# A change to a kernel

A Trainium2 kernel in raw Bass. Each change is traced through the code before it is run; then its result is given, and at the end why.

## The inputs

The reference program's inputs, by name, type and shape:

~~~text
L0_attn_hidden_states: float32 [4, 256, 512]
L0_attn_Wq: float32 [512, 512]
L0_attn_Wk: float32 [128, 512]
L0_attn_Wv: float32 [128, 512]
L0_attn_Wo: float32 [512, 512]
L0_ffn_w_gate: float32 [8, 170, 64]
L0_ffn_w_up: float32 [8, 170, 64]
L0_ffn_w_down: float32 [8, 64, 170]
L1_attn_Wq: float32 [512, 512]
L1_attn_Wk: float32 [512, 512]
L1_attn_Wv: float32 [512, 512]
L1_attn_Wo: float32 [512, 512]
L1_ffn_qweight: int32 [64, 512]
L1_ffn_qzeros: int32 [4, 64]
L1_ffn_scales: float16 [4, 512]
L1_ffn_g_idx: int32 [512]
L1_ffn_bias: float16 [512]
L2_attn_Wq: float32 [512, 512]
L2_attn_Wk: float32 [512, 128]
L2_attn_Wv: float32 [512, 128]
L2_attn_Wo: float32 [512, 512]
L2_ffn_w1: float32 [1792, 512]
L2_ffn_w1_scale: float32 [14, 4]
L2_ffn_w3: float32 [1792, 512]
L2_ffn_w3_scale: float32 [14, 4]
L2_ffn_w2: float32 [512, 1792]
L2_ffn_w2_scale: float32 [4, 14]
L3_attn_Wq: float32 [512, 512]
L3_attn_Wk: float32 [512, 128]
L3_attn_Wv: float32 [512, 128]
L3_attn_Wo: float32 [512, 512]
L3_ffn_U1: float32 [512, 128]
L3_ffn_V1: float32 [128, 2752]
L3_ffn_U2: float32 [1376, 128]
L3_ffn_V2: float32 [128, 512]
L3_ffn_b1: float32 [2752]
L3_ffn_b2: float32 [512]
~~~

## The kernel

This version passes the check below. Parts that the changes do not touch are left out, as marked.

~~~python
from contextlib import ExitStack
import concourse.bass as bass
import numpy as np
from concourse import mybir
F32 = mybir.dt.float32
F32R = mybir.dt.float32r
BF16 = mybir.dt.bfloat16
F16 = mybir.dt.float16
I32 = mybir.dt.int32
ALU = mybir.AluOpType
ACT = mybir.ActivationFunctionType
AX = mybir.AxisListType
P = 128
D = 512
KC = D // P
SEQS, SEQ = 4, 256
TILES = SEQS * SEQ // P
HEADS, HD = 32, 16
UNITS = 2 * SEQS
RUN = 2 * UNITS
UH = 16
GROUPS = UH // 4
LEAD = GROUPS + 1
LAYERS = 4
GQA = [True, False, True, True]
CAUSAL = [True, False, True, True]
ROPE = [True, False, True, True]
ROPE_BASE = {0: 10000.0, 2: 500000.0, 3: 10000.0}
EPS = 1e-5
SPLIT = 16
# ... lines 31 to 37 stand in the diff
HC2 = 14
HC3 = 11
INTER3 = 1376
OCT = 8
HBUFS = {0: 4, 2: 4, 3: 5}
W2BUFS = 4
HIDDEN_CHUNKS = {0: HC0, 2: HC2, 3: HC3}
LAG = {0: 3, 2: 1, 3: 2}
LATE_ROWS = {6: (4, 5), 8: (6, 7)}
def octonion_table():
    s = np.zeros((8, 8, 8), np.float32)
    s[0, 0, 0] = 1.0
    for i in range(1, 8):
        s[0, i, i] = 1.0
# ... lines 52 to 120 left out
        self.sem = ctx.enter_context(nc.semaphore(name))
        self.per_layer = per_layer
    def at(self, layer, n):
        return self.sem, sum(self.per_layer[:layer]) + n
class Banks:
    def __init__(self, nc, ctx):
        self.ps = ctx.enter_context(nc.psum_tensor("bank", [P, 8, 512], F32))
# ... lines 128 to 130 left out
        self.where = {}
        self.holder = [None] * 8
    def claim(self, key, bank, n=1):
        earlier = [self.emptied(k) for k in dict.fromkeys(self.holder[bank:bank + n]) if k is not None]
        self.where[key] = (bank, self.uses[bank], n)
# ... lines 136 to 138 left out
    def tensor(self, key):
        bank, _, n = self.where[key]
        return self.ps[:, bank, :] if n == 1 else self.ps[:, bank:bank + n, :]
    def filled(self, key):
        bank, use, _ = self.where[key]
        return self.full[bank], use + 1
    def emptied(self, key):
        bank, use, _ = self.where[key]
        return self.free[bank], use + 1
    def fills(self, key):
        return self.full[self.where[key][0]]
    def empties(self, key):
        return self.free[self.where[key][0]]
def program(nc, a, out):
    ctx = ExitStack()
    with ctx:
# ... lines 155 to 159 left out
        def place(name, shape, dt, at=None):
            size = 2 if dt in (BF16, F16) else 4
            n = size
            for s in shape[1:]:
                n *= s
            n = (n + 31) // 32 * 32
            off = top[0] if at is None else at[0]
            t = nc.alloc_sbuf_tensor_at(name, shape, dt, offset=off)
            if at is None:
                top[0] += n
            else:
                at[0] += n
            names[name] = (off, n)
            return t
        def place_both(name, shape, at=None):
            whole = place(f"{name}_whole", shape, F32, at)
            return whole, nc.alloc_sbuf_tensor_at(name, shape, F32R, offset=names[f"{name}_whole"][0])
        x = place("x", [P, TILES, D], F32)
        gate = place("gate", [P, TILES, D], F32)
# ... lines 179 to 186 stand in the diff
        moments = place("moments", [P, TILES, 2], F32)
        vareps = place("vareps", [P, TILES], F32)
        minus_half = place("minus_half", [P, TILES], F32)
        rstd = place("rstd", [P, TILES], F32)
        xT_hi = place("xT_hi", [P, KC, TILES * P], F32R)
        xT_whole = nc.alloc_sbuf_tensor_at("xT_whole", [P, KC, TILES * P], F32, offset=names["xT_hi"][0])
        xT_lo = place("xT_lo", [P, KC, TILES * P], F32R)
        from_xT_hi, from_xT_lo = names["xT_hi"][0], names["xT_lo"][0]
        QKV_BYTES = 2 * KC * 768 * 4
        WA = top[0]
        top[0] += QKV_BYTES
        WP = top[0]
        top[0] += 2 * KC * D * 4
        R = top[0]
# ... lines 201 to 219 left out
        at = [WA]
        Wqkv1 = [place(f"Wqkv1_{hh}", [P, KC, 768], F32, at) for hh in range(2)]
        of_run = {}
        def attention_set(l, where, probs1):
            w = AttentionBuffers()
            kh = 4 if GQA[l] else UH
            w.kn = kh // 2
            w.vh = kh + 1 if GQA[l] else UH
            def put(kind, shape, dt, step=None, n=2):
                if (l // 2, kind, str(shape), dt) not in of_run:
                    at = [R + where[kind]]
                    ts = of_run[l // 2, kind, str(shape), dt] = []
                    for i in range(n):
                        ts.append(place(f"{kind}{l}_{i}", shape, dt, at))
                        if step:
                            at[0] = R + where[kind] + (i + 1) * step
                return of_run[l // 2, kind, str(shape), dt]
            w.qstack = put("qstack", [P, UH, 64], F32R)
            w.kstack = put("kstack", [P, w.kn, 2, 64], F32R)
            w.qk = put("qk", [P, UH + kh, HD], F32)
            if ROPE[l]:
                w.rc = put("rope_cos", [P, UH + kh, HD], F32)
                w.rs = put("rope_sin", [P, UH + kh, HD], F32)
                w.qkr = w.rc
            w.qT = put("qT", [P, UH // 2, SEQ], F32R, where["qT_step"])
            w.kT = put("kT", [P, where["kT_slots"], SEQ], F32R, where["qT_step"])
            w.key_step = where["kT_slots"] // w.kn
            w.Vflat = put("V", [P, 2 * where["V_heads"] * CELL + 32 - CELL], F32, where["V_step"], 4)
            w.V = [vf[:, 0:2 * w.vh * CELL].rearrange("p (t h c) -> p t h c", t=2, h=w.vh) for vf in w.Vflat]
            at = [R + where["probs"]]
# ... lines 250 to 255 left out
            w.negmax = put("negmax", [P, 2, UH], F32)
            w.negmaxT = put("negmaxT", [UH, SEQ], F32R)
# ... lines 258 to 260 left out
        first = {"qstack": WP - R, "kstack": WP - R + 8192, "rope_cos": WP - R + 10240, "rope_sin": WP - R + 12800,
                 "qT": 0, "kT": 8192, "qT_step": 16384, "kT_slots": UH // 2, "scaled": 32768, "pvT": 34816, "recip": 82560, "ring": 53248,
                 "pv": 65536, "V": 67712, "V_step": 2624, "V_heads": UH, "qk": 78208, "negmax": 82304,
                 "negmaxT": 82624, "probs": 84672}
        second = {"qT": 61440, "kT": 69632, "qT_step": -61440, "kT_slots": 2, "pv": 71680, "probs": 12288, "ring": 24576,
                  "qstack": 73728, "kstack": 81920, "rope_cos": 83968, "rope_sin": 86528, "qk": 89088,
                  "V": 91648, "V_step": 864, "V_heads": 5, "scaled": 95104, "pvT": 97152, "recip": 99456, "negmax": 99200, "negmaxT": 99520}
        after_first = 101056
        A = [attention_set(0, first, 0), attention_set(1, first, 0), attention_set(2, second, P), attention_set(3, second, P)]
        ctx_whole, ctx_lo, ctx_hi = [], [], []
        for r, where in enumerate((first, second)):
            at = [R + where["ring"]]
# ... lines 273 to 286 left out
        silu, h_hi, h_whole, h_lo = {}, {}, {}, {}
        for l, at_silu, at_h in ((0, hidden_from, [hidden_from + 4096 * (i + 1) for i in range(HBUFS[0])]),
                                 (2, WA, [WA + 4096, WA + 8192, R + second["ring"], R + second["ring"] + 4096]),
                                 (3, R + second["kstack"], [R + second["kstack"] + 4096, R + second["qstack"],
                                                            R + second["qstack"] + 4096, R + second["qT"],
                                                            R + second["qT"] + 4096])):
            silu[l], h_hi[l], h_whole[l], h_lo[l] = hidden_places(l, [at_silu], at_h)
        at = [R]
        W0_whole, W0 = zip(place_both("Wgate0", [P, KC, HC0 * P], at), place_both("Wup0", [P, KC, HC0 * P], at),
                           place_both("Wdown0", [P, HC0, D], at))
        absum = place("absum", [P, 3], F32, at)
        tscale = place("tscale", [P, 3], F32, at)
        tinv = place("tinv", [P, 3], F32, at)
        rounder = place("rounder", [P, 1], F32, at)
# ... lines 301 to 308 stand in the diff
                    for m in range(2)]
        at = [from_xT_lo]
        W1n = place("W1n", [P, KC, D], I32, at)
        W1f = nc.alloc_sbuf_tensor_at("W1f", [P, KC, D], F32, offset=from_xT_lo)
        W1 = nc.alloc_sbuf_tensor_at("W1", [P, KC, D], F32R, offset=from_xT_lo)
        x1_hi = [place(f"x1_hi{i}", [P, KC, P], F32R, at) for i in range(2)]
        x1_lo = [place(f"x1_lo{i}", [P, KC, P], F32R, at) for i in range(2)]
        assert at[0] == from_xT_lo + 16384
        at = [from_xT_lo + 8192]
        W1q = place("W1q", [P, D], I32, at)
        gidx = place("gidx", [4, D], I32, at)
        zn = place("zn", [4, 64, 8], I32, at)
        from_zq = at[0]
        zq = place("zq", [4, 64], I32, at)
# ... lines 323 to 328 left out
        at = [from_zq]
        W1h = [place(f"W1h{i}", [P, D], F16, at) for i in range(2)]
        assert at[0] == from_xT_lo + 16384
        at = [R + after_first]
# ... lines 333 to 335 left out
        at = [names["ctxT0_hi"][0]]
        tanh1 = [place(f"tanh1_{i}", [P, D], F32, at) for i in range(2)]
        at = [R + 102496]
# ... lines 339 to 350 left out
        at = [WB]
# ... lines 352 to 362 left out
        at = [R + 10240]
        PT_lo.append(place("PT_lo1", [P, 512], F32R, at))
        at = [R]
# ... lines 366 to 369 left out
        at = [from_xT_hi]
# ... lines 371 to 373 left out
        at = [from_xT_lo]
# ... lines 375 to 381 left out
        x_in = [sem(f"x_loaded{i}") for i in range(SEQS)]
        ident_in = sem("identity_loaded")
        signs_in = sem("signs_loaded")
        const_in = sem("constants_loaded")
        qkv_in = [[sem(f"wqkv_loaded{l}_{i}") for i in range(2)] for l in range(LAYERS)]
        wo_in = sem("wo_loaded")
        ffn_in = [sem(f"ffn_weights_loaded{i}") for i in range(3)]
        ffn1_in = sem("ffn1_weights_loaded")
        bias1_in = sem("bias1_loaded")
        ffn3_in = [sem("ffn3_low_rank_loaded"), sem("ffn3_wide_loaded"), sem("bias2_loaded")]
        scales2_in = sem("block_scales_loaded")
        w2_in = [sem(f"ffn2_chunk_loaded{i}") for i in range(W2BUFS)]
        m_rows = [sem(f"max_rows_placed{i}") for i in range(2)]
        out_done = sem("output_stored")
# ... lines 396 to 402 stand in the diff
        ln_rstd = mark("row_rstd", [SEQS] * 4)
        xn_ready = mark("rows_normalised", [TILES] * 4)
        xT_high = mark("xT_high", [TILES, 0, TILES, TILES])
        pieces0, need_gate_up, need_down, after_step = ternary_pieces()
        gate_summed = mark("gate_weights_abs_summed", [1, 0, 0, 0])
        abs_summed = mark("weights_abs_summed", [2, 0, 0, 0])
        inverse_mean = mark("inverse_mean", [3, 0, 0, 0])
        tern_rounded = mark("ternary_rounded", [2 + HC0, 0, 0, 0])
        tern_clipped = mark("ternary_clipped", [2 + HC0, 0, 0, 0])
        padding_set = mark("padding_set", [2, 0, 0, 0])
        tern_ready = mark("ternary_ready", [len(pieces0), 0, 0, 0])
        deq = mark("dequant_steps", [0, 12 + 2 * KC, 0, 0])
        deq_done = mark("dequantised", [0, KC, 0, 0])
        w_scaled = mark("weights_scaled", [0, 0, 2 * HC2, 0])
# ... lines 417 to 428 left out
        b1_halved = mark("b1_halved", [0, 0, 0, 1])
        gate_formed = mark("gate_formed", [0, 0, 0, CHUNKS3_EARLY])
        bias_set = mark("bias2_parts", [0, 0, 0, 3])
        wqkv_high = mark("wqkv_high", [KC, 0, KC, KC])
        wo_high = mark("wo_high", [KC, 0, KC, KC])
        wqkv_low = mark("wqkv_low", [KC, 0, KC, KC])
        wo_low = mark("wo_low", [KC, 0, KC, KC])
        ctx_scaled = mark("context_scaled", [4 * SEQS] * 4)
        values_turned = mark("weighed_values_turned", [4 * SEQS] * 4)
        ctx_turned = mark("context_turned", [4 * SEQS] * 4)
        ctx_high = mark("context_high", [4 * SEQS, 0, 4 * SEQS, 4 * SEQS])
        ctx_low = mark("context_low", [4 * SEQS, 0, 4 * SEQS, 4 * SEQS])
        rope_part = mark("rope_parts", [32, 0, 32, 32])
        rope_done = mark("rope_done", [16, 0, 16, 16])
# ... lines 443 to 449 stand in the diff
        x_done = mark("x_updated", [TILES] * 4)
        def chunk_used(l, e):
            n, j = divmod(e, HIDDEN_CHUNKS[l])
            if j == HIDDEN_CHUNKS[l] - 1:
                return B.filled(("out", l, 4 * n + 3) if l != 3 else ("low2", n))
            return h_used.at(l, n * (HIDDEN_CHUNKS[l] - 1) + j + 1)
        def ternary_source(i):
            return compact0[i][:] if i < 2 else W0_whole[2][:, i - 2, :].rearrange("p (k o) -> p k o", k=OCT)
        def wqkv_piece(l, p):
            return [W[l][p // 2][:, 2 * (p % 2):2 * (p % 2) + 2, :] for W in (Wqkv_hi, Wqkv_whole, Wqkv_lo)]
        def wo_piece(l, c):
            return [W[l // 2][:, c] for W in (Wo_hi, Wo_whole, Wo_lo)]
        def earlier(l, u):
            if u > 0:
# ... lines 464 to 472 left out
        def _(pe):
            mm = nc.tensor.matmul
# ... lines 475 to 493 left out
            def half_chunk(l, e, which, bank):
# ... lines 495 to 530 left out
                for c, (lh, rh) in enumerate(terms):
# ... lines 532 to 534 left out
                    ins = mm(ps[:], lh, rh, start=(c == 0), stop=(c == len(terms) - 1))
                ins.then_inc(B.fills(key), 1)
            def down(l, e, tiles=range(4)):
# ... lines 538 to 548 left out
                for t in tiles if l != 3 else range(1):
# ... lines 550 to 564 left out
                    for c, (lh, rh) in enumerate(terms):
                        ins = mm(B.tensor(key), lh, rh, start=(j == 0 and c == 0), stop=(j == C - 1 and c == len(terms) - 1))
# ... lines 567 to 570 left out
            def weight_sum(m):
# ... lines 572 to 574 left out
                mm(ps[:, 0:1], ones[:], absum[:, m:m + 1], start=True, stop=True).then_inc(B.fills(key), 1)
            def low_rank_in(n):
# ... lines 577 to 582 left out
                for c in range(KC):
                    terms = [(W3_hi["U1"], xT_hi), (W3_hi["U1"], xT_lo), (W3_lo["U1"], xT_hi)]
                    for k, (w, xs) in enumerate(terms):
                        ins = mm(ps[:], w[:, c, :], xs[:, c, tok], start=(c == 0 and k == 0), stop=(c == KC - 1 and k == 2))
                ins.then_inc(B.fills(key), 1)
            def low_rank_out(n):
# ... lines 589 to 593 left out
                for t in range(4 * n, 4 * n + 4):
# ... lines 595 to 602 left out
                    mm(ps[:], zh, W3_hi["V2"][:], start=False, stop=False)
                    mm(ps[:], zh, W3_lo["V2"][:], start=False, stop=False)
                    mm(ps[:], zl, W3_hi["V2"][:], start=False, stop=True).then_inc(B.fills(key), 1)
            def output_bias(t, bank):
# ... lines 607 to 609 left out
                mm(ps[:], ones_row[:], b2_hi[:], start=True, stop=False)
                mm(ps[:], ones_row[:], b2_lo[:], start=False, stop=False)
            def group_values(c):
                if c == 0:
                    pe.wait_ge(*deq.at(1, 12))
                for which, src in ((0, zf), (1, sf)):
                    key = ("group", c, which)
                    ps = claim(key, which)
                    mm(ps[:], onehot[:, c * P:(c + 1) * P], src[:], start=True, stop=True).then_inc(B.fills(key), 1)
            def tile1(t, bank):
                key = ("out", 1, t)
                ps = claim(key, bank)
                if t == 0:
                    pe.wait_ge(*deq_done.at(1, KC))
                    pe.wait_ge(bias1_in, 16)
                pe.wait_ge(*x1_low.at(1, t + 1))
                for c in range(KC):
                    mm(ps[:], x1_hi[t % 2][:, c, :], W1[:, c, :], start=(c == 0), stop=False)
                    mm(ps[:], x1_lo[t % 2][:, c, :], W1[:, c, :], start=False, stop=False)
                mm(ps[:], ones16[:], bias1[:], start=False, stop=True).then_inc(B.fills(key), 1)
            def project(l, u, tau, bank, between=None):
                t, hh = 2 * (u // 2) + tau, u % 2
                if u < 2 and tau == 0:
                    if GQA[l]:
                        pe.wait_ge(*wqkv_low.at(l, 2 * u + 2))
# ... lines 635 to 641 stand in the diff
                    ps = claim(key, bank + (key[0] == "v"))
                    terms = []
                    for c in range(KC):
                        tok = slice(t * P, (t + 1) * P)
                        if GQA[l]:
                            wh, wl = Wqkv_hi[l][hh][:, c, :], Wqkv_lo[l][hh][:, c, :]
                            xh, xl = xT_hi[:, c, tok], xT_lo[:, c, tok]
                            terms += [(xh, wh), (xh, wl), (xl, wh)]
                        else:
                            terms += [(xT_whole[:, c, tok], Wqkv1[hh][:, c, c0:c0 + width])]
                    for c, (lh, rh) in enumerate(terms):
                        if between is not None and c == len(terms) // 2:
                            between()
                        ins = mm(ps[:, 0:width], lh, rh, start=(c == 0), stop=(c == len(terms) - 1))
                    ins.then_inc(B.fills(key), 1)
            def turn_stacks(l, u, half):
                turn_queries(l, u, half, QKV_BANK)
                turn_keys(l, u, half, *KEYS_BANKS[GQA[l]])
            def turn_queries(l, u, half, bank):
                for tau in range(2):
                    i = 2 * u + tau
                    pe.wait_ge(*pads.at(l, PADS[l]))
                    pe.wait_ge(*stack_hi.at(l, HI * (i + 1)))
                    pe.wait_ge(*stack_lo.at(l, 2 * (i + 1)))
                    key = ("qT", l, u, tau, half)
                    ps = claim(key, bank + tau)
                    for p in range(4):
                        ins = nc.tensor.transpose(ps[:, p * P:(p + 1) * P].bitcast(F32R),
                                                  A[l].qstack[tau][:, 8 * half + 2 * p:8 * half + 2 * p + 2, :]
                                                  .rearrange("p h s -> p (h s)"), ident_r[:])
                    ins.then_inc(B.fills(key), 1)
            def turn_keys(l, u, half, bank, banks=1):
                n = A[l].kn // 2
                key = ("kT", l, u, half)
# ... lines 676 to 679 left out
                for tau in range(2):
                    for p in range(n):
                        ins = nc.tensor.transpose(ps[:, tau, p * P:(p + 1) * P].bitcast(F32R),
                                                  A[l].kstack[tau][:, n * half + p, :, :].rearrange("p h s -> p (h s)"),
                                                  ident_r[:])
                ins.then_inc(B.fills(key), 1)
            def scores_rows(r, G, qb, banks=None):
# ... lines 687 to 689 left out
                    for tau in range(2):
                        pe.wait_ge(*B.emptied(("qT", l, u, tau, g // 2)))
                    pe.wait_ge(*B.emptied(("kT", l, u, g // 2)))
                nk = (qb + 1) * P if CAUSAL[l] else SEQ
                key = ("S", l, u, g, qb)
                ps = claim(key, *(banks or ROWS[qb]))
                for pl in range(2):
                    for par in range(2):
                        half = slice(64 * par, 64 * par + 64)
                        ins = mm(ps[:, par, pl * nk:(pl + 1) * nk], A[l].qT[u % 2][half, 2 * g + pl, qb * P:(qb + 1) * P],
                                 A[l].kT[u % 2][half, key_slot(l, g, pl), 0:nk], start=(pl == 0),
                                 stop=(pl == 1 and not CAUSAL[l]))
                if CAUSAL[l]:
# ... lines 703 to 711 stand in the diff
                ps = claim(key, MAX_BANK[GQA[l]] if bank is None else bank)
                pe.wait_ge(*B.emptied(("S", l, u, GROUPS - 1, 1)))
                for qb in range(2):
                    ins = nc.tensor.transpose(ps[0:UH, qb * P:(qb + 1) * P], A[l].negmax[u % 2][:, qb, :], ident[:])
                ins.then_inc(B.fills(key), 1)
            def scores_cols(l, u, g, kb):
                if g == 0 and kb == 1:
                    pe.wait_ge(m_rows[u % 2], 32 * (4 * l + u // 2 + 1))
                q0 = kb * P if CAUSAL[l] else 0
                nq = SEQ - q0
                key = ("ST", l, u, g, kb)
                if not GQA[l] and kb == 1:
                    halves = [claim(key + (par,), COLS[kb][0] + par) for par in range(2)]
                    for pl in range(2):
                        for par in range(2):
                            r = slice(64 * par, 64 * par + 64)
                            ins = mm(halves[par][:, pl * nq:(pl + 1) * nq], A[l].kT[u % 2][r, key_slot(l, g, pl), kb * P:(kb + 1) * P],
                                     A[l].qT[u % 2][r, 2 * g + pl, q0:SEQ], start=True, stop=True)
                            if pl == 1:
                                ins.then_inc(B.fills(key + (par,)), 1)
                    return
                ps = claim(key, *COLS[kb])
                for pairs in ((0, 2),) if GQA[l] else ((0, 1), (1, 2)):
                    n = pairs[1] - pairs[0]
                    for par in range(2):
                        r = slice(64 * par, 64 * par + 64)
                        ins = mm(ps[:, par, pairs[0] * nq:pairs[1] * nq].rearrange("p (h q) -> p h q", h=n),
# ... lines 739 to 741 left out
            def weigh_values(r, G, slot):
# ... lines 743 to 746 left out
                if CAUSAL[l]:
# ... lines 748 to 752 left out
                for kb in range(2):
                    q0 = kb * P if CAUSAL[l] else 0
                    for i in range(4):
                        kv = 2 * (i // 2) + g // 2 if GQA[l] else 8 * (i // 2) + 2 * g + i % 2
                        ins = mm(ps[32 * i:32 * i + 32, q0:SEQ], A[l].Vflat[u % 4][:, (kb * A[l].vh + kv) * CELL:(kb * A[l].vh + kv) * CELL + 32],
# ... lines 758 to 760 left out
            def project_out(l, b, tau, bank):
# ... lines 762 to 779 left out
                for c, (lh, rh) in enumerate(terms):
                    ins = mm(ps[:], lh, rh, start=(c == 0), stop=(c == len(terms) - 1))
# ... lines 782 to 954 left out
        def _(act):
            copy = ACT.Copy
            def empty(key, dst, src, func=copy, **kw):
                act.wait_ge(*B.filled(key))
                return nc.scalar.activation(dst, src, func, **kw)
# ... lines 960 to 1021 left out
            def out_tile(l, t):
# ... lines 1023 to 1030 left out
                if l == 3:
                    dst = silu3[t % 2][:]
                    if t >= 2:
                        act.wait_ge(*gated.at(l, t - 1))
                else:
                    dst = gate[:, t, :]
                nc.scalar.activation(dst, B.tensor(key), ACT.Silu, **kw).then_inc(B.empties(key), 1)
# ... lines 1038 to 1057 left out
            def low_rank_high(key, dst):
                act.wait_ge(*B.filled(key))
                nc.scalar.activation(dst, B.tensor(key), copy).then_inc(pz_high.sem, 1)
# ... lines 1061 to 1180 left out
            def stack_high(l, u, tau):
# ... lines 1182 to 1188 left out
                qs = A[l].qstack[tau][:]
                ks = A[l].kstack[tau][:].rearrange("p n h s -> p (n h) s")
                n = 2 * A[l].kn
# ... lines 1192 to 1194 left out
                dst = qs[:, :, 0:48].rearrange("p h (s d) -> p h s d", d=SPLIT)[:, :, 0:3:2, :]
                nc.scalar.activation(dst, src[:, 0:UH, :].unsqueeze(2).to_broadcast([P, UH, 2, HD]), copy).then_inc(stack_hi.sem, 1)
                nc.scalar.activation(ks[:, :, 0:32].rearrange("p n (s d) -> p n s d", d=SPLIT),
                                     src[:, UH:UH + n, :].unsqueeze(2).to_broadcast([P, n, 2, HD]), copy).then_inc(stack_hi.sem, 1)
            def take_stacks(l, u, half):
                for tau in range(2):
                    key = ("qT", l, u, tau, half)
                    act.wait_ge(*B.filled(key))
                    nc.scalar.activation(A[l].qT[u % 2][:, 4 * half:4 * half + 4, tau * P:(tau + 1) * P],
                                         B.tensor(key).rearrange("p (a t) -> p a t", a=4), copy).then_inc(B.empties(key), 1)
            def take_key_stacks(l, u, half):
                if GQA[l]:
                    key = ("kT", l, u, half)
                    act.wait_ge(*B.filled(key))
                    nc.scalar.activation(A[l].kT[u % 2][:, A[l].key_step * half, :], B.tensor(key)[:, 0:SEQ],
                                         copy).then_inc(B.empties(key), 1)
            def exponentials(r, G, kb):
# ... lines 1212 to 1215 left out
                q0 = kb * P if CAUSAL[l] else 0
                nq = SEQ - q0
                key = ("ST", l, u, g, kb)
                if not GQA[l] and kb == 1:
                    for par in range(2):
                        half = key + (par,)
                        act.wait_ge(*B.filled(half))
                        nc.scalar.activation(A[l].probs[gi % 2][kb][:, 2 * par:2 * par + 2, :],
                                             B.tensor(half).rearrange("p (h q) -> p h q", h=2),
                                             ACT.Exp, scale=0.25).then_inc(B.empties(half), 1)
# ... lines 1226 to 1292 left out
            nc.scalar.activation(ident_r[:], ident[:], copy).then_inc(mask_set.sem, 1)
# ... lines 1294 to 1306 left out
        def _(dve):
# ... lines 1308 to 1331 left out
            def scale_rows(l, b):
                dve.wait_ge(*ln_rstd.at(l, b + 1))
                for t in (2 * b, 2 * b + 1):
                    dst, src = xn[t][:], x[:, t, :]
                    if l == 1:
                        dst = xn[t][:].rearrange("p (s r) -> p r s", s=8)
                        src = x[:, t, :].rearrange("p (r s) -> p r s", s=8)
                    v.tensor_scalar(dst, src, moments[:, t, 0:1], rstd[:, t:t + 1], ALU.subtract,
# ... lines 1340 to 1364 left out
            def ternary(i0, i1):
# ... lines 1366 to 1368 left out
                for m, k in pieces0[i0:i1]:
                    dve.wait_ge(*tern_clipped.at(0, m + 1 if m < 2 else 3 + k))
                    if m == 2:
                        w = ternary_source(2 + k)
                        v.scalar_tensor_tensor(W0[2][:, k, :].rearrange("p (k o) -> p k o", k=OCT), w, ROUND,
                                               sign_hid[:, k, :].unsqueeze(2).to_broadcast(list(w.shape)),
                                               ALU.subtract, ALU.mult).then_inc(tern_ready.sem, 1)
                        continue
                    for c in range(KC):
                        j = 2 * (c ^ k)
                        dst = W0[m][:, c, 2 * k * WIDTH0:(2 * k + 2) * WIDTH0].rearrange("p (k o) -> p k o", k=2)
                        ins = v.scalar_tensor_tensor(dst, compact0[m][:, j:j + 2, :], ROUND,
                                                     sign_in[:, c, 2 * k:2 * k + 2].unsqueeze(2).to_broadcast([P, 2, WIDTH0]),
                                                     ALU.subtract, ALU.mult)
                    ins.then_inc(tern_ready.sem, 1)
            def unpack(part):
                def words(c):
                    for half in range(2):
                        r = slice(64 * half, 64 * half + 64)
                        v.tensor_scalar(W1n[r, c, :], W1q[r, :], 4 * (2 * c + half), 15,
# ... lines 1389 to 1405 left out
            def dequantise(c):
                kz, ks = ("group", c, 0), ("group", c, 1)
# ... lines 1408 to 1411 left out
                dve.wait_ge(*B.filled(ks))
                if c >= 2:
                    dve.wait_ge(*deq_done.at(1, c - 1))
                v.tensor_tensor(W1h[c % 2][:], W1f[:, c, :], B.tensor(ks)[:], ALU.mult).then_inc(B.empties(ks), 1)
                dve.wait_ge(*B.emptied(ks))
# ... lines 1417 to 1421 left out
            def scale_weights(e):
# ... lines 1423 to 1426 left out
                v.tensor_tensor(w, w, s2[:, e % HC2, :].unsqueeze(2).to_broadcast([P, 3 * KC, P]),
# ... lines 1428 to 1475 left out
            def low_rank_low(i, key, high, dst):
                dve.wait_ge(*pz_high.at(3, i + 1))
                v.tensor_tensor(dst, B.tensor(key), high.bitcast(F32), ALU.subtract).then_inc(B.empties(key), 1)
# ... lines 1479 to 1490 left out
                dve.wait_ge(*wqkv_high.at(l, p + 1))
                v.tensor_tensor(lo, whole, hi.bitcast(F32), ALU.subtract).then_inc(wqkv_low.sem, 1)
            def ffn0():
                dve.wait_ge(signs_in, 32)
                first_pieces()
                ternary(2, after_step[1])
                for e in range(2 * HC0):
                    if e == 1:
                        weight_sum(2)
                        weight_mean(2)
                    if e + 2 in LATE_ROWS:
                        row_statistics(0, LATE_ROWS[e + 2][0] // 2)
                    if e + 1 in LATE_ROWS:
# ... lines 1504 to 1511 stand in the diff
                    for t in LATE_ROWS.get(e, ()):
                        transposed_low(0, t)
                    if HC0 < e <= HC0 + 4:
                        wqkv_low_part(0, e - HC0 - 1)
                    if e == 2 * HC0 - 4:
                        rope(0, 0, 0)
                    if e == 2 * HC0 - 3:
                        rope(0, 0, 1)
                    if e == 2 * HC0 - 2:
                        rope(0, 1, 0)
                rope(0, 1, 1)
                for half in range(2):
                    take_key_stacks(0, 0, half)
# ... lines 1525 to 1612 left out
            def rope(l, u, tau):
# ... lines 1614 to 1621 left out
                v.tensor_tensor(tc[:], src[:, 0:20, :], cosT[l][:, tau, :].unsqueeze(1).to_broadcast([P, 20, HD]),
                                ALU.mult).then_inc(rope_part.sem, 1)
                halves = [P, 20, 2, HD // 2]
                v.tensor_tensor(ts[:].rearrange("p h (e d) -> p h e d", e=2),
                                src[:, 0:20, :].rearrange("p h (e d) -> p h e d", e=2)[:, :, ::-1, :],
                                sinT[l][:, tau, :].rearrange("p (e d) -> p e d", e=2).unsqueeze(1).to_broadcast(halves),
# ... lines 1628 to 1630 left out
            def row_max(r, G, qb):
                l, gi = group(r, G)
                u, g = divmod(gi, GROUPS)
                nk = (qb + 1) * P if CAUSAL[l] else SEQ
                key = ("S", l, u, g, qb)
                dve.wait_ge(*B.filled(key))
                v.tensor_reduce(A[l].negmax[u % 2][:, qb, :].rearrange("p (b h) -> p b h", b=2)[:, :, 2 * g:2 * g + 2],
                                B.tensor(key)[:, :, 0:2 * nk].rearrange("p b (h k) -> p b h k", h=2),
                                AX.X, ALU.max, negate=True).then_inc(B.empties(key), 1)
            def take_key_stacks(l, u, half):
                key = ("kT", l, u, half)
                dve.wait_ge(*B.filled(key))
                if GQA[l]:
                    v.tensor_copy(A[l].kT[u % 2][:, A[l].key_step * half, :], B.tensor(key)[:, 0:SEQ]).then_inc(B.empties(key), 1)
                else:
                    n = A[l].kn // 2
                    dst = A[l].kT[u % 2][:, n * half:n * half + n, :]
                    v.tensor_copy(dst.rearrange("p s (t q) -> p t s q", t=2),
                                  B.tensor(key).rearrange("p t (s q) -> p t s q", s=n)).then_inc(B.empties(key), 1)
            def take_max(l, u):
                key = ("mT", l, u)
                dve.wait_ge(*B.filled(key))
                v.tensor_copy(A[l].negmaxT[u % 2][:], B.tensor(key)[0:UH, 0:SEQ]).then_inc(B.empties(key), 1)
# ... lines 1654 to 1761 left out
        def _(pool):
            gp = nc.gpsimd
            def inverse_deviation(l, b):
                pool.wait_ge(*ln_var.at(l, b + 1))
                gp.tensor_tensor(rstd[:, 2 * b:2 * b + 2], vareps[:, 2 * b:2 * b + 2], minus_half[:, 0:2],
                                 ALU.pow).then_inc(ln_rstd.sem, 1)
            def add_rows(l, b, tau):
                t = 2 * b + tau
                pool.wait_ge(*B.emptied(("O", l, b, tau)))
                gp.tensor_tensor(x[:, t, :], x[:, t, :], gate[:, t, :], ALU.add).then_inc(x_done.sem, 1)
            def weights_low(l, i):
                pool.wait_ge(*w_high.at(l, i + 1))
                if l == 2:
                    for k in range(0, 3 * KC, KC):
                        hi, whole, lo = (W[i % W2BUFS][:, k:k + KC, :] for W in (W2_hi, W2_whole, W2_lo))
                        ins = gp.tensor_tensor(lo, whole, hi.bitcast(F32), ALU.subtract)
                else:
                    hi, whole, lo = (part3(W, i) for W in (W3_hi, W3_whole, W3_lo))
                    ins = gp.tensor_tensor(lo, whole, hi.bitcast(F32), ALU.subtract)
                ins.then_inc(w_low.sem, 1)
            def hidden_low(e):
                pool.wait_ge(*h_high.at(3, e + 1))
                gp.tensor_tensor(h_lo[3][e % HBUFS[3]][:], h_whole[3][e % HBUFS[3]][:], h_hi[3][e % HBUFS[3]][:].bitcast(F32),
                                 ALU.subtract).then_inc(h_low.sem, 1)
            def wo_low_part(l, c):
                hi, whole, lo = wo_piece(l, c)
                pool.wait_ge(*wo_high.at(l, c + 1))
                gp.tensor_tensor(lo, whole, hi.bitcast(F32), ALU.subtract).then_inc(wo_low.sem, 1)
            def wqkv_low_part(l, p):
                hi, whole, lo = wqkv_piece(l, p)
                pool.wait_ge(*wqkv_high.at(l, p + 1))
# ... lines 1793 to 1803 stand in the diff
                    gp.memset(A[l + 1].V[i][:, :, :, HD + 1:CELL], 0.0).then_inc(pads.sem, 1)
                    gp.memset(A[l].V[i][:, :, 4, 0:HD], 0.0).then_inc(pads.sem, 1)
                    if not GQA[l + 1]:
                        gp.memset(A[l + 1].Vflat[i][:, 2 * A[l + 1].vh * CELL:], 0.0).then_inc(pads.sem, 1)
            def scale_context(r, q):
                l, qi = pair(r, q)
                if q >= 2:
                    ll, qq = pair(r, q - 2)
                    pool.wait_ge(*ctx_turned.at(ll, qq + 1))
                pool.wait_ge(*rs_ready.at(l, qi + 1))
                gp.tensor_tensor(A[l].scaled[q % 2][:].rearrange("p b (g d) -> p g b d", g=2), A[l].pvT[:, :, :, 0:HD],
                                 A[l].recip[:].unsqueeze(3).to_broadcast([P, 2, SEQ // 32, HD]),
                                 ALU.mult).then_inc(ctx_scaled.sem, 1)
            def context_low(r, q):
                l, qi = pair(r, q)
                if GQA[l]:
                    pool.wait_ge(*ctx_high.at(l, qi + 1))
                    gp.tensor_tensor(ctx_lo[r][:, q % RING, :], ctx_whole[r][:, q % RING, :],
                                     ctx_hi[r][:, q % RING, :].bitcast(F32), ALU.subtract).then_inc(ctx_low.sem, 1)
            def stack_low(l, u, tau):
# ... lines 1824 to 1826 left out
                qs, ks = A[l].qstack[i % 2], A[l].kstack[i % 2]
                gp.tensor_tensor(qs[:, :, 16:32], src[:, 0:UH, :], qs[:].bitcast(F32)[:, :, 0:16],
                                 ALU.subtract).then_inc(stack_lo.sem, 1)
                n = 2 * A[l].kn
                ks = ks[:].rearrange("p n h s -> p (n h) s")
                gp.tensor_tensor(ks[:, :, 32:48], src[:, UH:UH + n, :], ks.bitcast(F32)[:, :, 0:16],
                                 ALU.subtract).then_inc(stack_lo.sem, 1)
            def cut_future(r, G):
                l, gi = group(r, G)
                u, g = divmod(gi, GROUPS)
                for kb in (1, 0):
# ... lines 1838 to 1840 left out
                    gp.affine_select(out=blk, in_=blk, compare_op=ALU.is_ge, fill=0.0, base=0,
                                     pattern=[[0, 4], [1, P]], channel_multiplier=-1).then_inc(causal_cut.sem, 1)
            def slot(r, G):
                U, g = divmod(G, GROUPS)
                l, u = unit(r, U)
                if CAUSAL[l]:
# ... lines 1847 to 1893 left out
            def ffn3():
                for e in range(CHUNKS3_EARLY, 2 * HC3):
                    if e < 2 * HC3 - 1:
                        hidden_low(e - 1)
                    if e == CHUNKS3_EARLY:
                        scale_context(1, RUN * GROUPS // 2 - 1)
                    if e == CHUNKS3_EARLY + 1:
                        context_low(1, RUN * GROUPS // 2 - 2)
                    if e == CHUNKS3_EARLY + 2:
                        context_low(1, RUN * GROUPS // 2 - 1)
                        pool.wait_ge(*bias_set.at(3, 1))
                        gp.memset(ones_row[:].bitcast(F32), 1.0).then_inc(bias_set.sem, 1)
                        gp.tensor_tensor(b2_lo[:], b2_whole[:], b2_hi[:].bitcast(F32), ALU.subtract).then_inc(bias_set.sem, 1)
            pool.wait_ge(*ones_set.at(0, 3))
            for b in range(2):
                inverse_deviation(0, b)
            for m in range(2):
                gp.memset(W0[m][:, :, HID0:].bitcast(F32), 0.0).then_inc(padding_set.sem, 1)
# ... lines 1912 to 1917 stand in the diff
                    stack_low(0, u, tau)
            for G in range(RUN * GROUPS):
                slot(0, G)
            ffn2()
            for G in range(RUN * GROUPS):
                slot(1, G)
            ffn3()
        @block.sync
        def _(sp):
            xv = a["x"].rearrange("(t p) d -> p t d", p=P)
            def load(dst, src, s):
                sp.dma_start(dst, src).then_inc(s, 16)
            load(ident[:], a["ident"], ident_in)
            for b in range(2):
                load(x[:, 2 * b:2 * b + 2, :], xv[:, 2 * b:2 * b + 2, :], x_in[b])
            load(compact0[0][:], a["Wg0"], ffn_in[0])
            load(compact0[1][:], a["Wu0"], ffn_in[1])
            load(sign_in[:], a["sign_in"], signs_in)
            load(sign_hid[:], a["sign_hid"], signs_in)
            for b in range(2, SEQS):
# ... lines 1938 to 1944 stand in the diff
            assert n == CONSTS
            def load_chunk(e):
                if e >= W2BUFS:
                    sp.wait_ge(*chunk_used(2, e - W2BUFS))
                load(W2_whole[e % W2BUFS][:], a["w123"][:, e % HC2], w2_in[e % W2BUFS])
            def place_maxima(r, U):
                l, u = unit(r, U)
                sp.wait_ge(*B.emptied(("mT", l, u)))
                for par in range(2):
                    row = 64 * par + STACK
                    load(A[l].qT[u % 2][row:row + 1, :, :].bitcast(F32), A[l].negmaxT[u % 2][8 * par:8 * par + 8, :].bitcast(F32),
                         m_rows[u % 2])
            def loads_0(U):
                if U in (4, 5):
                    sp.wait_ge(*B.filled(("qkv", 0, U + 2, 1)))
                    load(Wqkv1[U - 4][:], a["Wqkv1"][:, :, U - 4, :], qkv_in[1][U - 4])
                if U == 5:
                    for dst, name in [(W1q, "qweight"), (zq, "qzeros"), (sh, "scales"), (gidx, "g_idx"), (four, "four")]:
                        load(dst[:], a[name], ffn1_in)
# ... lines 1964 to 1974 left out
            def loads_1(U):
# ... lines 1976 to 1979 left out
                if U == 6:
                    sp.wait_ge(*B.filled(("qkv", 2, UNITS - 1, 1)))
                    for dst, name in [(W3_whole[n], n) for n in ("U1", "U2", "V2")] + [(b1, "b1")]:
                        load(dst[:], a[name], ffn3_in[0])
# ... lines 1984 to 2013 left out
                    sp.wait_ge(*x_done.at(1, TILES))
                if W2BUFS + 3 <= e < W2BUFS + 5:
                    hh = e - W2BUFS - 3
                    load(Wqkv_whole[2][hh][:], a["Wqkv2"][:, :, hh, :], qkv_in[2][hh])
            sp.wait_ge(*chunk_used(2, 2 * HC2 - 3))
            load(Wo_whole[1][:], a["Wo2"], wo_in)
            place_maxima(1, 0)
            for G in range(RUN * GROUPS):
                slot(1, G)
            sp.wait_ge(*B.filled(("ST", 3, UNITS - 1, GROUPS - 1, 0)))
            load(b2_whole[:], a["b2"], ffn3_in[2])
            ov = out.rearrange("(t p) d -> p t d", p=P)
            for t in range(TILES):
                sp.wait_ge(*x_done.at(LAYERS - 1, t + 1))
                sp.dma_start(ov[:, t:t + 1, :], x[:, t:t + 1, :]).then_inc(out_done, 16)
            sp.wait_ge(out_done, 16 * TILES)
CONSTS = 8
LOADS1 = 5
LOADS3 = {0: 4, 1: 1}
def layouts(inputs):
    g = {k: np.asarray(v) for k, v in inputs.items()}
    o = {"x": g["L0_attn_hidden_states"].reshape(SEQS * SEQ, D)}
# ... lines 2036 to 2050 stand in the diff
    hid = np.minimum(np.arange(HC0 * P) // 170, 7)
    o["sign_hid"] = np.ascontiguousarray(sign[hid].reshape(HC0, P, OCT).transpose(1, 0, 2))
    for l in (0, 2, 3):
        inv = (1.0 / np.float32(ROPE_BASE[l]) ** (np.arange(0, HD, 2, dtype=np.float32) / HD)).astype(np.float32)
        ang = (np.arange(SEQ, dtype=np.float32)[:, None] * inv[None, :]).astype(np.float32)
        c, s = np.cos(ang), np.sin(ang)
        o[f"cos{l}"] = np.ascontiguousarray(np.concatenate([c, c], 1).reshape(2, P, HD).transpose(1, 0, 2)).astype(np.float32)
        o[f"sin{l}"] = np.ascontiguousarray(np.concatenate([-s, s], 1).reshape(2, P, HD).transpose(1, 0, 2)).astype(np.float32)
    shift_order = np.arange(D).reshape(64, 8).T.reshape(-1)
    halves = np.concatenate([np.arange(0, HD, 2), np.arange(1, HD, 2)])
    for l in range(LAYERS):
        wq, wk, wv, wo = (g[f"L{l}_attn_{n}"] for n in ("Wq", "Wk", "Wv", "Wo"))
        if l < 2:
            wq, wk, wv, wo = wq.T, wk.T, wv.T, wo.T
        if l == 1:
            wq, wk, wv = wq[shift_order], wk[shift_order], wv[shift_order]
        of_pairs = [8 * (j % 2) + j // 2 for j in range(UH)]
        q = wq.reshape(D, 2, UH, HD)[:, :, of_pairs]
        k = wk.reshape(D, 2, -1, HD)[:, :, [0, 2, 1, 3] if GQA[l] else of_pairs]
        wo = wo.reshape(2, UH, HD, D)[:, [8 * (j % 8 // 4) + 2 * (2 * (j // 8) + j % 2) + j // 2 % 2 for j in range(UH)]].reshape(D, D)
# ... lines 2071 to 2073 left out
        w = np.concatenate([y.reshape(D, 2, -1) for y in (q, k, v)], axis=2)
        o[f"Wqkv{l}"] = np.ascontiguousarray(w.reshape(KC, P, 2, -1).transpose(1, 0, 2, 3))
        o[f"Wo{l}"] = np.ascontiguousarray(wo.reshape(KC, P, D).transpose(1, 0, 2))
    assert (which == np.arange(OCT)[:, None] ^ np.arange(OCT)[None, :]).all()
    for name, key in (("Wg0", "w_gate"), ("Wu0", "w_up")):
        w = g[f"L0_ffn_{key}"].transpose(2, 0, 1)
        o[name] = np.ascontiguousarray(np.concatenate([w, w[:, np.arange(OCT) ^ 1]]))
    w = g["L0_ffn_w_down"][which].transpose(0, 3, 1, 2).reshape(HID0, D)
    pad = np.zeros((HC0 * P, D), np.float32)
# ... lines 2083 to 2085 left out
    o["qweight"] = np.concatenate([qw, qw])
# ... lines 2087 to 2089 left out
    o["four"] = np.arange(4, dtype=np.float32).reshape(4, 1)
# ... lines 2091 to 2099 left out
    o["w123"] = np.ascontiguousarray(np.concatenate(blocks, axis=2))
    o["w123s"] = np.ascontiguousarray(np.repeat(np.concatenate(scales, axis=1)[None], P, axis=0))
    o["U1"] = np.ascontiguousarray(g["L3_ffn_U1"].reshape(KC, P, P).transpose(1, 0, 2))
    v1 = np.zeros((P, 2, HC3 * P), np.float32)
    v1[:, :, :INTER3] = g["L3_ffn_V1"].reshape(P, 2, INTER3)
    o["V1"] = v1.reshape(P, 2, HC3, P)
    u2 = np.zeros((HC3 * P, P), np.float32)
# ... lines 2107 to 2109 left out
    bb = np.zeros((2, HC3 * P), np.float32)
# ... lines 2111 to 2114 left out
def kernel(**inputs):
# ... lines 2116 to 2123 left out
    out = nc.dram_tensor("out_0", (SEQS, SEQ, D), _mybir.dt.float32, kind="ExternalOutput").ap()
# ... lines 2125 to 2127 left out
~~~

## The check

Each version is built for the chip and then run in the instruction-level simulator with its race detector on. The run must end, and the outputs must be finite and agree with the reference within bounds. A version can fail by a data race, a semaphore race, a deadlock, NaN or inf, wrong values, a read of memory that it has not written, or a refusal by the build. The simulator fills memory that was never written with NaN and refuses most reads of bytes that still belong to an earlier tile.

## Change 1, to the kernel above

~~~diff
--- before.py
+++ after.py
@@ -31,7 +31,7 @@
 STACK = 3 * SPLIT
 CELL = HD + 4
 RING = 6
-NEG = -1.0e30
+NEG = -2.0 ** 100
 ROUND = 1.5 * 2.0 ** 23
 WIDTH0 = 1366 // 8
 HID0, HC0 = 8 * WIDTH0, 11
@@ -179,8 +179,8 @@
         xn = [nc.alloc_sbuf_tensor_at(f"xn{i}", [P, D], F32, offset=names["gate"][0] + i * D * 4) for i in range(TILES)]
         ident = place("ident", [P, P], F32)
         ident_r = place("ident_r", [P, P], F32R)
-        cut_rows = place("cut_rows", [P, 2, P], BF16)
-        cut_keys = place("cut_keys", [P, 2, 2, 64], BF16)
+        cuts = place("cuts", [P, 5, 64], BF16)
+        half_marks = place("half_marks", [P, 2], F32)
         cosT = {l: place(f"cos{l}", [P, 2, HD], F32) for l in (0, 2, 3)}
         sinT = {l: place(f"sin{l}", [P, 2, HD], F32) for l in (0, 2, 3)}
         stats = place("stats", [P, TILES, 6], F32)
@@ -301,8 +301,7 @@
         assert at[0] <= R + first["V"] and R + first["negmax"] <= hidden_from
         at = [WP]
         ones = place("ones", [P, P], F32, at)
-        cut_rows_f = place("cut_rows_f", [P, 2, P], F32, at)
-        cut_keys_f = place("cut_keys_f", [P, 2, 2, 64], F32, at)
+        cuts_f = place("cuts_f", [P, 5, 64], F32, at)
         sign_in = place("sign_in", [P, KC, OCT], F32, at)
         sign_hid = place("sign_hid", [P, HC0, OCT], F32, at)
         compact0 = [nc.alloc_sbuf_tensor_at(f"compact{m}", [P, OCT, WIDTH0], F32, offset=WA + m * QKV_BYTES // 2)
@@ -396,7 +395,7 @@
         def mark(name, per_layer):
             return Mark(nc, ctx, name, per_layer)
         ones_set = mark("ones_set", [3, 0, 0, 0])
-        mask_set = mark("mask_set", [3, 0, 0, 0])
+        mask_set = mark("mask_set", [2, 0, 0, 0])
         ln_stat = mark("row_stats", [TILES] * 4)
         ln_mom = mark("row_moments", [TILES] * 4)
         ln_var = mark("row_variance", [SEQS] * 4)
@@ -443,7 +442,7 @@
         HI = 2
         stack_hi = mark("stack_hi", [16 * HI] * 4)
         stack_lo = mark("stack_lo", [32] * 4)
-        PADS = [6 + 4 * 4, 4, 6 + 3 * 4, 0]
+        PADS = [6 + 7 + 4 * 4, 4, 6 + 7 + 3 * 4, 0]
         pads = mark("pads_set", PADS)
         causal_cut = mark("causal_cut", [64, 0, 64, 64])
         rs_ready = mark("reciprocal_ready", [4 * SEQS] * 4)
@@ -635,7 +634,7 @@
                     else:
                         pe.wait_ge(qkv_in[l][u], 16)
                 if u == 0 and tau == 0:
-                    pe.wait_ge(*mask_set.at(0, 3))
+                    pe.wait_ge(*mask_set.at(0, 2))
                 pe.wait_ge(*B.emptied(("xT", l, t)))
                 for key, c0, width in ([(("qkv", l, u, tau), 0, 384)] if GQA[l] else
                                        [(("qkv", l, u, tau), 0, 512), (("v", l, u, tau), 512, 256)]):
@@ -703,9 +702,9 @@
                     for j in range(2):
                         for par in range(2):
                             half = slice(64 * par, 64 * par + 64)
+                            dst = ps[64 * j:64 * j + 64, par, 0:2 * nk].rearrange("p (h k) -> p h k", h=2)
                             k0 = nk - P + 64 * j
-                            dst = ps[:, par, 0:2 * nk].rearrange("p (h k) -> p h k", h=2)[:, :, k0:k0 + 64]
-                            ins = mm(dst, cut_rows[half, j, :], cut_keys[half, j, :, :], start=False, stop=(j == 1))
+                            ins = mm(dst[:, :, k0:k0 + 64], cuts[half, 0, :], cuts[half, 1:3, :], start=False, stop=True)
                 ins.then_inc(B.fills(key), 1)
             def turn_max(l, u, bank=None):
                 key = ("mT", l, u)
@@ -1504,8 +1503,7 @@
                         scale_rows(0, LATE_ROWS[e + 1][0] // 2)
                     if e == 2:
                         dve.wait_ge(const_in, 16 * CONSTS)
-                        v.tensor_copy(cut_rows[:], cut_rows_f[:]).then_inc(mask_set.sem, 1)
-                        v.tensor_copy(cut_keys[:], cut_keys_f[:]).then_inc(mask_set.sem, 1)
+                        v.tensor_copy(cuts[:], cuts_f[:]).then_inc(mask_set.sem, 1)
                     if e + 2 < HC0 + LAG[0]:
                         ternary(after_step[e + 1], after_step[e + 2])
                     hidden(0, e)
@@ -1793,11 +1791,24 @@
                 gp.tensor_tensor(lo, whole, hi.bitcast(F32), ALU.subtract).then_inc(wqkv_low.sem, 1)
             def set_key_pads(l):
                 for i in range(2):
-                    gp.memset(A[l].kstack[i][:, :, :, STACK:STACK + 1].bitcast(F32), 1.0).then_inc(pads.sem, 1)
-                    gp.memset(A[l].kstack[i][:, :, :, STACK + 1:64].bitcast(F32), 0.0).then_inc(pads.sem, 1)
+                    kr = A[l].kstack[i][:].rearrange("p n h s -> p (n h) s")
+                    ks = kr.bitcast(F32)
+                    gp.memset(ks[:, :, STACK:STACK + 1], 1.0).then_inc(pads.sem, 1)
+                    c = STACK + 1
+                    if CAUSAL[l]:
+                        if i == 1:
+                            gp.memset(ks[:, :, c:c + 1], 0.0).then_inc(pads.sem, 1)
+                        c += i
+                        gp.tensor_copy(kr[:, :, c], half_marks[:, 1:2].to_broadcast([P, 2 * A[l].kn])).then_inc(pads.sem, 1)
+                        c += 1
+                    gp.memset(ks[:, :, c:64], 0.0).then_inc(pads.sem, 1)
             def set_pads(l):
                 for i in range(2):
-                    gp.memset(A[l].qstack[i][:, :, STACK:64].bitcast(F32), 0.0).then_inc(pads.sem, 1)
+                    qs = A[l].qstack[i][:].bitcast(F32)
+                    c = STACK + 1 + i
+                    gp.memset(qs[:, :, STACK:c], 0.0).then_inc(pads.sem, 1)
+                    gp.tensor_copy(A[l].qstack[i][:, :, c], half_marks[:, 0:1].to_broadcast([P, UH])).then_inc(pads.sem, 1)
+                    gp.memset(qs[:, :, c + 1:64], 0.0).then_inc(pads.sem, 1)
                 set_key_pads(l)
                 for i in range(4):
                     gp.memset(A[l + 1].V[i][:, :, :, HD:HD + 1], 1.0).then_inc(pads.sem, 1)
@@ -1912,6 +1923,7 @@
             for b in range(2, SEQS):
                 inverse_deviation(0, b)
             pool.wait_ge(*B.filled(("up", 0, 1, 4)))
+            pool.wait_ge(const_in, 16 * CONSTS)
             set_pads(0)
             for u in range(2):
                 for tau in range(2):
@@ -1938,7 +1950,7 @@
                 load(x[:, 2 * b:2 * b + 2, :], xv[:, 2 * b:2 * b + 2, :], x_in[b])
             load(W0_whole[2][:], a["Wd0"], ffn_in[2])
             n = 0
-            for dst, name in [(cut_rows_f, "cut_rows"), (cut_keys_f, "cut_keys")] + [(cosT[l], f"cos{l}") for l in (0, 2, 3)] + \
+            for dst, name in [(cuts_f, "cuts"), (half_marks, "half_marks")] + [(cosT[l], f"cos{l}") for l in (0, 2, 3)] + \
                     [(sinT[l], f"sin{l}") for l in (0, 2, 3)]:
                 load(dst[:], a[name], const_in)
                 n += 1
@@ -2036,15 +2048,13 @@
     eye = np.eye(P, dtype=np.float32)
     o["ident"] = eye
     r = np.arange(64)
-    rows = np.zeros((64, 2, P), np.float32)
-    rows[r, 0, r] = 1
-    rows[r[:63], 1, 64 + r[:63]] = 1
-    rows[63, 1, 0:64] = 1
-    keys = np.zeros((64, 2, 2, 64), np.float32)
-    keys[:] = np.where(r[None, :] > r[:, None], np.float32(NEG), np.float32(0))[:, None, None, :]
-    keys[63, 1] = NEG
-    o["cut_rows"] = np.concatenate([rows, rows])
-    o["cut_keys"] = np.concatenate([keys, keys])
+    cuts = np.zeros((64, 5, 64), np.float32)
+    cuts[r, 0, r] = 1
+    cuts[:, 1:3] = np.where(r[None, :] > r[:, None], np.float32(NEG), np.float32(0))[:, None, :]
+    cuts[:, 3:5] = np.where(r[None, :] < r[:, None], np.float32(NEG), np.float32(0))[:, None, :]
+    second = np.arange(P) >= 64
+    o["half_marks"] = np.stack([np.where(second, 0.0, 1.0), np.where(second, NEG, 0.0)], 1).astype(np.float32)
+    o["cuts"] = np.concatenate([cuts, cuts])
     which, sign = octonion_table()
     i_of = np.arange(D) // 64
     o["sign_in"] = np.ascontiguousarray(sign[i_of].reshape(KC, P, OCT).transpose(1, 0, 2))
~~~

### Trace

**Step 1. The hunks in order.**
- `NEG` goes from -1e30 to -2^100, which is exact in bf16 and f32.
- SBUF: `cut_rows` and `cut_keys` (512 B each) give way to `cuts` [P,5,64] bf16 (640 B) and `half_marks` [P,2] f32 (32 B padded).
- The staging tensors in WP become one `cuts_f` of 1280 B in place of 2048 B.
- `mask_set` goes from 3 to 2.
- `PADS` gains 7 in layers 0 and 2.
- The PE wait in `project` becomes `mask_set.at(0, 2)`.
- `scores_rows`: the mask matmul writes partitions `64*j:64*j+64` of the S banks, with `cuts[half,0,:]` and `cuts[half,1:3,:]`, and `stop=True`.
- DVE: one copy `cuts_f` to `cuts`, one `mask_set` increment.
- Pool: `set_key_pads` and `set_pads` write mark columns 49 and 50 of `kstack` and `qstack`.
- Pool gains `wait_ge(const_in, 16 * CONSTS)`.
- SP loads `cuts` and `half_marks` on `const_in`.
- Host: new arrays `cuts` and `half_marks`.

**Step 2. Space and loads.** The permanent area shrinks by 352 B and the WP staging by 768 B, so no limit comes closer. The load list holds 2 + 3 + 3 = 8 entries, which meets `assert n == CONSTS`. Both readers wait for the full 128.

**Step 3. `mask_set`.** The printed increments are the ScalarE copy into `ident_r` and one DVE copy, total 2. PE waits for the total, so only both together meet it. `scores_rows` follows `project(0, 0, 0)` on PE, and `cuts` is therefore written before its first read.

**Step 4. Who writes `half_marks`?** The DMA alone, under that name, in permanent space. `set_pads(0)` runs after the new Pool wait. The load sits early on SP with no printed wait ahead of it, so no cycle forms. Later calls follow on the same Pool queue.

**Step 5. Counting `pads`.** Old `set_pads(0)`: 2 query memsets, 4 key memsets, and 4 × 4 for V (ones, zeros, head 4, Vflat tail because `GQA[1]` is False), total 22 = 6 + 16.
New queries: 3 per `i`, 6 in all. New keys, causal: `i = 0` gives the ones column, the copy and the tail, 3. `i = 1` gives ones, zero, copy and tail, 4. That makes 7. The total is 13 + 16 = 29 = 6 + 7 + 16.
Layer 2: 13 + 12 = 25 = 6 + 7 + 12. Layer 1, not causal: 2 per `i`, 4, as in `PADS[1]`. The cumulative waits are 29, 33, 58 and 58, each a full total.

**Step 6. Do the pad writes overlap or leave a gap?** `STACK` = 48.
- Queries, `i = 0`: `c = 49`; zero 48:49, copy 49, zero 50:64.
- Queries, `i = 1`: `c = 50`; zero 48:50, copy 50, zero 51:64.
- Keys, `i = 0`: one at 48, copy 49, zero 50:64.
- Keys, `i = 1`: one at 48, zero 49, copy 50, zero 51:64.

The ranges are disjoint and cover 48:64. No Pool instruction here reads what another wrote. `stack_low` reads columns 0:16 and writes 16:32 or 32:48. The copies are GpSimd SBUF to SBUF with a stride-0 source and an F32R destination. The existing `gp.tensor_tensor(qs[:, :, 16:32], ...)` writes F32R from the same engine. The destination is the tensor the transposes read as F32R, so the dtype agrees with the consumer.

**Step 7. What the marks add to a score.** `turn_queries` puts the 64 slots of each head on partitions, so slot 49 or 50 is a contraction row. The query mark is 1 for tokens 0 to 63 of a tile and 0 after. The key mark is NEG for tokens 64 to 127 and 0 before.
- qb = 0, keys of tile 0: row 49 gives NEG where q < 64 and k ≥ 64. That is the block the old `rows[63, 1, 0:64]` masked.
- qb = 1, keys of tile 0: the query mark is in row 50 and the key row 50 is 0; the key mark in row 49 meets a query 0. The sum is 0, unmasked as required.
- qb = 1, keys of tile 1: row 50 gives NEG on the same off-diagonal block.
- `scores_cols` kb = 1, q0 = 128: the same block, where key > query. `Exp` gives 0, and `cut_future` would zero it anyway.

Products are 0 × NEG = -0 or NEG, finite. `place_maxima` overwrites row 48 only.

**Step 8. Layer 1 shares `qstack`.** The `of_run` key `(l // 2, kind, shape, dt)` gives layer 1 the same `qstack`, marks included. Its `kstack` has `kn = 8`, and `set_key_pads(1)` takes the non-causal path: `c = 49`, zero 49:64. The query mark meets 0 and layer 1 stays unmasked. Layer 3 shares both stacks with layer 2 and is causal, which fits `PADS[3] = 0`. The call site of `set_key_pads(1)` is left out.

**Step 9. The diagonal mask by hand.** For qb = 0: nk = 128, `k0` = 0 then 64. For qb = 1: nk = 256, `k0` = 128 then 192. With `j = 1` the output is partitions 64:128, shape [64, 2, 64]. The stationary operand is a 64×64 identity, so `out[m, h, k] = cuts[m, 1+h, k]`, NEG where k > m. Query `64j + m` against key `k0 + k` is the correct triangle. Planes 3:5 are loaded and unused. The output starts at partition 0 or 64, and the Trainium skill, TensorE: Matmul & The Clock Gate, takes the column tile from that start.

**Step 10. Do the mask matmuls accumulate?** Per bank, `pl = 0` has `start=True` over 128 partitions and clears the bits. `pl = 1` overwrites its columns and sets them. By the Trainium skill, PSUM — Partial Sum Buffer, a matmul without the first flag adds where bits are set, and the last flag has no effect on hardware. All target columns are set, so the mask adds. `stop=True` now appears twice per bank. The two matmuls cover disjoint quadrants (0-1 and 2-3), so each quadrant sees one start and one stop, and none is written after its stop.

**Step 11. PSUM bank conflict between row tiles?** The same page warns that different row tiles must not write one bank and quadrant together. Row tile `par` writes only `ps[:, par, ...]`, its own bank. The `j` pair shares a row tile and differs in column tile, on disjoint partitions. The last matmul carries `then_inc(B.fills(key), 1)`, and matmuls complete in program order, so `row_max` reads a finished bank.

**Step 12. Forecast.** Counts agree in Steps 3 and 5, and pad coverage is complete in Step 6. The new mask equals the old one in Steps 7 to 9. The riskiest new access is the Pool read of `half_marks`, closed by `pool.wait_ge(const_in, 16 * CONSTS)`. Next is the half-partition mask matmul, closed by the `par` index of `dst`. The residual risk is a builder objection to the 64×64 tile or the broadcast copy, which the printed lines do not show. The version should pass.

Verdict before the run: it passes the check (chance of passing: 77 in 100).

### Result

The version passed the check. It also gave the right result on a Trainium2 chip.

## Why change 1 passed

A near version failed with a data race:

~~~text
RaceCondition: Serialization hazard (Pool instruction with Q7 core 4 writing SBUF partitions 64-79 then Pool instruction with Q7 core 0 writing SBUF partitions 64-79): the earlier instruction is Pool instruction #12 and engine Pool is only synchronized with Pool instructions through #11 when the current instruction issues; two Q7 cores both reading, or both writing, the same 16 SBUF partitions at the same time can corrupt data and hang the Pool engine (seen on trn2 hardware). Make the Pool engine wait for the earlier instruction's completion before it issues the current one.
Earlier instruction:
[cut]
~~~

From that version to this one (the hunks that bear on the fault; 4 others are left out):

~~~diff
--- before.py
+++ after.py
@@ -1791,15 +1792,15 @@
             def set_key_pads(l):
                 for i in range(2):
-                    ks = A[l].kstack[i][:].bitcast(F32)
-                    gp.memset(ks[:, :, :, STACK:STACK + 1], 1.0).then_inc(pads.sem, 1)
+                    kr = A[l].kstack[i][:].rearrange("p n h s -> p (n h) s")
+                    ks = kr.bitcast(F32)
+                    gp.memset(ks[:, :, STACK:STACK + 1], 1.0).then_inc(pads.sem, 1)
                     c = STACK + 1
                     if CAUSAL[l]:
                         if i == 1:
-                            gp.memset(ks[:, :, :, c:c + 1], 0.0).then_inc(pads.sem, 1)
+                            gp.memset(ks[:, :, c:c + 1], 0.0).then_inc(pads.sem, 1)
                         c += i
-                        gp.memset(ks[0:64, :, :, c:c + 1], 0.0).then_inc(pads.sem, 1)
-                        gp.memset(ks[64:P, :, :, c:c + 1], NEG).then_inc(pads.sem, 1)
+                        gp.tensor_copy(kr[:, :, c], half_marks[:, 1:2].to_broadcast([P, 2 * A[l].kn])).then_inc(pads.sem, 1)
                         c += 1
-                    gp.memset(ks[:, :, :, c:64], 0.0).then_inc(pads.sem, 1)
+                    gp.memset(ks[:, :, c:64], 0.0).then_inc(pads.sem, 1)
             def set_pads(l):
                 for i in range(2):
@@ -1807,6 +1808,5 @@
                     c = STACK + 1 + i
                     gp.memset(qs[:, :, STACK:c], 0.0).then_inc(pads.sem, 1)
-                    gp.memset(qs[0:64, :, c:c + 1], 1.0).then_inc(pads.sem, 1)
-                    gp.memset(qs[64:P, :, c:c + 1], 0.0).then_inc(pads.sem, 1)
+                    gp.tensor_copy(A[l].qstack[i][:, :, c], half_marks[:, 0:1].to_broadcast([P, UH])).then_inc(pads.sem, 1)
                     gp.memset(qs[:, :, c + 1:64], 0.0).then_inc(pads.sem, 1)
                 set_key_pads(l)
@@ -1924,4 +1924,5 @@
                 inverse_deviation(0, b)
             pool.wait_ge(*B.filled(("up", 0, 1, 4)))
+            pool.wait_ge(const_in, 16 * CONSTS)
             set_pads(0)
             for u in range(2):
@@ -2052,4 +2053,6 @@
     cuts[:, 1:3] = np.where(r[None, :] > r[:, None], np.float32(NEG), np.float32(0))[:, None, :]
     cuts[:, 3:5] = np.where(r[None, :] < r[:, None], np.float32(NEG), np.float32(0))[:, None, :]
+    second = np.arange(P) >= 64
+    o["half_marks"] = np.stack([np.where(second, 0.0, 1.0), np.where(second, NEG, 0.0)], 1).astype(np.float32)
     o["cuts"] = np.concatenate([cuts, cuts])
     which, sign = octonion_table()
~~~

The weakest place is the run of unwaited Pool writes in `set_pads` and `set_key_pads`. The mark column needs one value on partitions 0-63 and another on 64-127.

The deciding rule comes from the message: two Q7 cores writing the same 16 partitions at the same time can corrupt data and hang Pool. The message speaks of partitions, so disjoint columns do not help. Cores are counted from the operand's start partition. The Trainium skill, GPSIMD Engine Reference, adds that consecutive Pool instructions are no barrier between cores.

The near version wrote `gp.memset(qs[64:P, :, c:c + 1], 0.0)`. Starting at 64, it puts core 0 on partitions 64-79, while a full-height memset puts core 4 there. The reported pair is likely this line after `gp.memset(qs[:, :, STACK:c], 0.0)`; the message shown does not name them. `ks[64:P, :, :, c:c + 1]` has the same form.

The passing version keeps that full-height memset and makes its neighbour full-height too: `gp.tensor_copy(A[l].qstack[i][:, :, c], half_marks[:, 0:1].to_broadcast([P, UH]))`. Every pad write starts at partition 0, so one core owns each 16 partitions throughout. The split at 64 lives in the loaded `half_marks`, whose read is ordered by `pool.wait_ge(const_in, 16 * CONSTS)`, value 128. The chip run also gave the right result.

The trace in hindsight. Steps 5 to 9 decided the forecast, and the counts hold (29, 33, 58, 58 in Step 5; 352 B and 768 B in Step 2). The risk that the near version shows was missed: Step 6 closed on disjoint columns and never checked that each Pool write starts at partition 0.

Step 7 is loose in "overwrites row 48 only": `row = 64 * par + STACK` gives partitions 48 and 112, which are slot 48 of each head, and neither is a mark row.

Step 6 took the F32R copy as legal from existing code. Step 7's remark on `cut_future` and Step 8's timing of `set_key_pads(1)` rested on left-out lines. The pass settles Step 12's doubts: the 64×64 mask matmul and the broadcast copy both build.

To carry over. When a change adds Pool writes next to others with no wait between them, check the start partition of each operand as well as its columns. A write that starts at partition 64 beside a full-height write puts two Q7 cores on the same 16 partitions.
